# A change to a kernel

A Trainium2 kernel in raw Bass. Each change is traced through the code before it is run; then its result is given, and at the end why.

## The inputs

From the reference program:

~~~python
kernel_name = 'mk_conv_seq_d2_conv_nchw1024_d26d3c'
~~~

The reference program's inputs, by name, type and shape:

~~~text
x: float32 [2, 1024, 64, 64]
L0_conv_w1: float32 [256, 1024, 1, 1]
L0_conv_g1: float32 [256]
L0_conv_b1: float32 [256]
L0_conv_m1: float32 [256]
L0_conv_v1: float32 [256]
L0_conv_w_off: float32 [18, 256, 3, 3]
L0_conv_b_off: float32 [18]
L0_conv_w2: float32 [256, 256, 3, 3]
L0_conv_g2: float32 [256]
L0_conv_b2: float32 [256]
L0_conv_m2: float32 [256]
L0_conv_v2: float32 [256]
L0_conv_w3: float32 [1024, 256, 1, 1]
L0_conv_g3: float32 [1024]
L0_conv_b3: float32 [1024]
L0_conv_m3: float32 [1024]
L0_conv_v3: float32 [1024]
L1_conv_Wt: float32 [512, 1024]
L1_conv_Wp: float32 [512, 1024]
L1_conv_Wg: float32 [512, 1024]
L1_conv_Wz: float32 [1024, 512]
L1_conv_gn_w: float32 [1024]
L1_conv_gn_b: float32 [1024]
~~~

## The kernel

This version passes the check below. Parts that the changes do not touch are left out, as marked.

~~~python
import concourse.bass as bass
from concourse import mybir
import math
fp32 = mybir.dt.float32
f32r = mybir.dt.float32r
i32 = mybir.dt.int32
ALU = mybir.AluOpType
ACT = mybir.ActivationFunctionType
AX = mybir.AxisListType
IMGS, CIN, CMID, SIDE, CP = 2, 1024, 256, 64, 512
PIX = SIDE * SIDE
NPX = 512
CHUNKS = PIX // NPX
ALLC = IMGS * CHUNKS
ROWS = NPX // SIDE
TILES = NPX // 128
KIN, KMID, KCP = CIN // 128, CMID // 128, CP // 128
TAPS = 9
NOFF = 2 * TAPS
HEAD, FOOT = 128, 192
OFFM = 2 * 3 * NOFF
EPS = 1e-5
# ... lines 23 to 29 stand in the diff
UNITS = PAIRS * TAPS
PADS = sum((7 if w else 0) + (3 if w < TAPS else 0) for w in WIDE)
GD = 3
GROUPS = 3 * KCP
XR = 3
ZRING = 71
ZT = KIN * CHUNKS
def gathers(u):
    p, t = divmod(u, TAPS)
# ... lines 39 to 62 stand in the diff
            ends.append(n)
    return ends
# ... lines 65 to 72 stand in the diff
        eng.wait_ge(sem, value)
def product(nc, out, wh, wl, xh, xl, first, last):
    nc.tensor.matmul(out, wh, xh, start=first, stop=False)
    nc.tensor.matmul(out, wh, xl, start=False, stop=False)
    return nc.tensor.matmul(out, wl, xh, start=False, stop=last)
class Memory:
    def __init__(self, nc):
        self.nc = nc
        self.at = 8320
    def put(self, name, shape, dt=fp32, at=None):
        size = 4
        for n in shape[1:]:
            size *= n
        if at is None:
            at = self.at
            self.at += (size + 31) // 32 * 32
        return self.nc.alloc_sbuf_tensor_at(name, shape, dt, offset=at)
    def region(self, size):
        at = self.at
        self.at += size
        return at
def program(nc, d):
    m = Memory(nc)
    KB = 1024
    G_AT = m.region(24 * KB)
    G = [m.put(f"g{i}", [128, 4, CMID], at=G_AT + 4 * KB * i) for i in range(2 * GD)]
    A_AT = m.region(8 * KB)
    A = m.put("a", [128, 8, CMID], at=A_AT)
    AO_AT = m.region(2 * KB)
    AO = m.put("ao", [128, 2, CMID], at=AO_AT)
    TBL = [m.put(f"tbl{i}", [128, 2, TAPS, 6]) for i in range(3)]
    IDENT = m.put("ident", [128, 128])
# ... lines 105 to 111 left out
    TOT, COEF = [m.put(f"tot{i}", [128, 3]) for i in range(IMGS)], [m.put(f"coef{i}", [128, 3]) for i in range(IMGS)]
# ... lines 113 to 119 left out
    XH = [m.put(f"xh{i}", [128, 2, NPX], f32r, at=R2 + 4 * KB * (XR + i)) for i in range(XR)]
    XL = [m.put(f"xl{i}", [128, 2, NPX], f32r, at=R2 + 4 * KB * (2 * XR + i)) for i in range(XR)]
    R3 = m.region(54 * KB)
    W2H, W2L = (m.put(n, [128, KMID, VC], f32r, at=R3 + i * 18 * KB) for i, n in enumerate(("w2h", "w2l")))
    VB = [m.put(f"vb{i}", [128, TAPS, CMID], at=R3 + 36 * KB + 9 * KB * i) for i in range(2)]
    R5 = m.region(30 * KB)
    O1H = [m.put(f"o1h{i}", [128, KMID, ROWS + 2, SIDE], f32r, at=R5 + 5 * KB * i) for i in range(3)]
    O1L = [m.put(f"o1l{i}", [128, KMID, ROWS + 2, SIDE], f32r, at=R5 + 5 * KB * (3 + i)) for i in range(3)]
    O1F = m.put("o1f", [128, KMID, NPX])
    Y = [m.put(f"y{i}", [OFFM, ROWS, SIDE]) for i in range(3)]
    WO = m.put("wo", [128, 6, 54])
    WOA, WOB = m.put("woa", [128, 6, OFFM], f32r), m.put("wob", [128, 6, OFFM], f32r)
# ... lines 132 to 134 left out
    BASEI = m.put("basei", [128, IMGS, HALF, TAPS])
# ... lines 136 to 138 left out
    TAB = m.put("tab", [128, HALF, TAPS, 6])
    W1R = m.put("w1r", [128, KIN * CMID], at=G_AT)
    W2R = m.put("w2r", [128, KMID, VC], at=G_AT + 8 * KB)
    W3H, W3L = (m.put(n, [128, KMID, CIN], f32r, at=R1 + i * 8 * KB) for i, n in enumerate(("w3h", "w3l")))
    XF = m.put("xf", [128, KIN, NPX], at=R2)
    wl_at = [R2 + 16 * KB, R2 + 24 * KB] + [R3 + 8 * KB * i for i in range(6)] + [R5 + 40 * KB, R5 + 48 * KB, None, R5 + 60 * KB + 128]
    WLH = [m.put(f"wlh{i}", [128, KIN, 128], f32r, at=R2 + 32 * KB if at is None else at) for i, at in enumerate(wl_at)]
# ... lines 146 to 152 stand in the diff
    STAGE = [m.put(f"stage{i}", [128, 1024], at=at) for i, at in enumerate(STAGE_AT)]
    WZH, WZL = m.put("wzh", [128, KIN, KCP, 128], f32r, at=R1), m.put("wzl", [128, KIN, KCP, 128], f32r, at=G_AT)
    XB = [m.put(f"xb{i}", [128, 2, NPX], at=G_AT + 16 * KB + 4 * KB * i) for i in range(2)]
    TB = m.put("tb", [128, KCP, NPX], at=A_AT)
    YH, YL = (m.put(n, [128, KCP, NPX], f32r, at=R2 + 8 * KB * i) for i, n in enumerate(("yh", "yl")))
    UB = [m.put(f"ub{i}", [128, NPX], at=R5 + 32 * KB + 2 * KB * i) for i in range(2)]
    z_at = [at + 2 * KB * i for g in range(GROUPS) for at in (wl_at[g] or R2 + 32 * KB, wl_at[g] + 4 * KB if wl_at[g] else R5 + 56 * KB) for i in range(2)]
    z_at += [R5 + 2 * KB * i for i in range(16)] + [R5 + 36 * KB, R5 + 38 * KB, R3 + 48 * KB, R3 + 50 * KB, R3 + 52 * KB, AO_AT, STAGE_AT[0]]
    Z = [m.put(f"z{i}", [128, NPX], at=at) for i, at in enumerate(z_at)]
    ZST = m.put("zst", [128, CHUNKS * KIN, 6], at=STAGE_AT[0] + 2 * KB)
    XT = XB + [m.put(f"xt{i}", [128, 2, NPX], at=at + 4 * KB * (i % 4)) for i, at in enumerate([R1] * 4 + [G_AT] * 4 + [R2] * 4)]
    BANK = [nc.alloc_psum_tensor(f"bank{i}", [128, NPX], fp32) for i in range(8)]
    ACC, OB = BANK[0:2], BANK[0:2]
    RING = [BANK[i] for i in (2, 3, 4, 7)]
    YP, OP = BANK[5], BANK[6]
    TR = BANK[5:7]
    ZB = [BANK[i] for i in (2, 3, 4, 7, 5, 6)]
    PT, PM = BANK[0], BANK[1]
    used = []
    def sem(name):
        used.append(nc.alloc_semaphore(name))
        return used[-1]
    def sems(name, n):
        return [sem(f"{name}{i}") for i in range(n)]
    w1_in, w2_in = sems("w1_in", 4), sems("w2_in", KMID)
    wo_in, bn_in, tabc_in, cst_in = (sem(n) for n in ("wo_in", "bn_in", "tabc_in", "cst_in"))
    eps_set, std_done, bn_chain = sem("eps_set"), sem("std_done"), sem("bn_chain")
    bi_step = sem("bi_step")
    pad_set, zero_set, pad_out = sem("pad_set"), sem("zero_set"), sem("pad_out")
    w1h_done, w1l_done, woh_done, wol_done, w2h_done, w2l_done = (sem(n) for n in ("w1h_done", "w1l_done", "woh_done", "wol_done", "w2h_done", "w2l_done"))
    x_in, xh_done, xl_done, x_used = sems("x_in", XR), sem("xh_done"), sem("xl_done"), sem("x_used")
    o1_done, o1h_done, o1l_done, halo_h, halo_l = (sem(n) for n in ("o1_done", "o1h_done", "o1l_done", "halo_h", "halo_l"))
    v_done, v_ev, vb_out = sem("v_done"), sem("v_ev"), sems("vb_out", 2)
# ... lines 186 to 194 stand in the diff
    sums_set, tot_done, totp_done, coef_done = sem("sums_set"), sem("tot_done"), sem("totp_done"), sem("coef_done")
    t_in, u_done, u2_done, yh_done, yl_done = sem("t_in"), sem("u_done"), sem("u2_done"), sem("yh_done"), sem("yl_done")
    z_done, z_ev, y_used, stat_done, ag_done = sem("z_done"), sem("z_ev"), sem("y_used"), sem("stat_done"), sem("ag_done")
    dev_done = sem("dev_done")
    mu_done, var_done, fin_chain, fstd_done, fin_ready = sem("mu_done"), sem("var_done"), sem("fin_chain"), sem("fstd_done"), sem("fin_ready")
    xb_in, sum_done, o_done, out_done = sems("xb_in", len(XT)), sem("sum_done"), sem("o_done"), sems("out_done", 8)
    x_v = d["x"].rearrange("i (k p) n -> i p k n", p=128)
    out_v = d["out"].rearrange("i (k p) n -> i p k n", p=128)
    def stores(img):
        return 2 if WIDE[img] in (0, TAPS) and WIDE[img] else 3 if WIDE[img] else 1
    def vb_count(tiles, b):
        return 16 * sum(stores(i // (CHUNKS * TILES)) for i in range(b, tiles, 2))
    def halo_h_count(s):
        return 2 * sum(1 for i in range(s + 1) if i % CHUNKS)
    def halo_l_count(s):
        return 2 * (s + 1) + 2 * sum(1 for i in range(s + 1) if i % CHUNKS == CHUNKS - 1)
    def stage_count(w):
        return sum(1 for i in range(w + 1) if stage_slot(i) == stage_slot(w))
    def stage_slot(w):
        return w % 3 if w < 2 + GROUPS - 1 else 0
# ... lines 215 to 221 left out
        return sum(1 for i in range(j + 1) if x1_slot(i) == x1_slot(j))
# ... lines 223 to 227 left out
        at = 2 * (w - 2 - GROUPS)
# ... lines 229 to 233 left out
    with nc.Block() as block:
        @block.sync
        def _(sp):
            def load_x(i):
                s, q = divmod(i, 4)
                at_least(sp, xl_done, i - XR + 1)
                sp.dma_start(XIN[i % XR][:], x_v[s // CHUNKS][:, 2 * q:2 * q + 2, s % CHUNKS * NPX:(s % CHUNKS + 1) * NPX]).then_inc(x_in[i % XR], 16)
            def store_v(s, t):
# ... lines 242 to 252 left out
                if w < TAPS:
                    dst = d["vone"][img][HEAD:HEAD + (TAPS - w) * PIX].rearrange("(t r) c -> r t c", r=PIX)[px:px + 128]
                    sp.dma_start(dst, VB[b][:, w:TAPS, :]).then_inc(vb_out[b], 16)
            def stage(w):
                if stage_user(w) is not None:
                    sp.wait_ge(wl_done, stage_user(w) + 1)
                src = d["w3"][:, w * CIN:(w + 1) * CIN] if w < 2 else d["wl1"][:, (w - 2) * 1024:(w - 1) * 1024] if w < 2 + GROUPS else \
                    d["wz"][:, (w - 2 - GROUPS) * 1024:(w - 1 - GROUPS) * 1024]
                sp.dma_start(STAGE[stage_slot(w)][:], src).then_inc(st_in[stage_slot(w)], 16)
# ... lines 262 to 274 left out
            for dst, src in ((IDENT, "ident"), (ONES, "ones"), (GN, "gn")):
                sp.dma_start(dst[:], d[src]).then_inc(cst_in, 16)
            def pads():
                sp.wait_ge(pad_set, 1)
                for img in range(IMGS):
                    w = WIDE[img]
                    if w:
                        t, end = d["vwide"][img], w * PIX + HEAD
                        for dst in (t[0:HEAD, 0:CMID], t[0:HEAD - SIDE, CMID:2 * CMID], t[end:end + 96, 0:CMID], t[end + 96:end + FOOT, 0:CMID],
                                    t[end - SIDE:end, CMID:2 * CMID], t[end:end + 96, CMID:2 * CMID], t[end + 96:end + FOOT, CMID:2 * CMID]):
                            sp.dma_start(dst, AO[0:dst.shape[0], 0, :]).then_inc(pad_out, 16)
                    if w < TAPS:
                        t, end = d["vone"][img], (TAPS - w) * PIX + HEAD
                        for dst in (t[0:HEAD], t[end:end + 96], t[end + 96:end + FOOT]):
                            sp.dma_start(dst, AO[0:dst.shape[0], 0, :]).then_inc(pad_out, 16)
            def table(i):
# ... lines 291 to 299 stand in the diff
                if s == ALLC - 1:
                    for w in range(3):
                        stage(w)
                if s == ALLC:
                    stage(3)
                if s:
                    for t in range(TILES):
                        store_v(s - 1, t)
                        if s == ALLC and t < 3:
                            stage(4 + t)
                if s > 4 and s % 4 == 2:
                    table((s - 6) // 4)
            def load_xf(n, h):
                if n == 0:
                    sp.wait_ge(x_used, 4 * ALLC)
                else:
                    sp.wait_ge(x1l_done, KIN * (n - 1) + 4 * h + 4)
                    sp.wait_ge(x1_out[h], 16 * n)
                src = x_v[n // CHUNKS][:, 4 * h:4 * h + 4, n % CHUNKS * NPX:(n % CHUNKS + 1) * NPX]
                sp.dma_start(XF[:, 4 * h:4 * h + 4, :], src).then_inc(xf_in[h], 16)
            def load_acl(n, i):
                p = 2 * n + i // 2
                if n == 0 and i < 2:
# ... lines 323 to 344 stand in the diff
                sp.wait_ge(t_out, 16 * KCP * (zc + 1))
                at_least(sp, yl_done, KCP * zc)
# ... lines 347 to 383 stand in the diff
                sp.dma_start(XT[slot][:], d["x1"][j // 4][:, 2 * (j % 4):2 * (j % 4) + 2, :]).then_inc(xb_in[slot], 16)
            def store_out(i):
                n, k = i // KIN % CHUNKS, i % KIN
                sp.wait_ge(o_done, i + 1)
                at_least(sp, out_done[i % 8], 16 * (i // 8))
                sp.dma_start(out_v[i // (KIN * CHUNKS)][:, k, n * NPX:(n + 1) * NPX], Z[i % ZRING][:]).then_inc(out_done[i % 8], 16)
            for zc in range(1, CHUNKS + 1):
                load_t(zc)
            for h in range(2):
                sp.wait_ge(x1_out[h], 16 * ALLC)
# ... lines 394 to 413 left out
        def _(pool):
            nc.gpsimd.memset(AO[:], 0.0).then_inc(pad_set, 1)
            def load_tbl(p):
# ... lines 417 to 419 left out
                pool.dma_start(TBL[p % 3][:], d["tbl"][img][:, 2 * k:2 * k + 2]).then_inc(tbl_in[p % 3], 16)
            def store_acc(p):
                pool.wait_ge(fold_done, p + 1)
                pool.dma_start(d["acc"][p], AO[:]).then_inc(ao_out, 16)
            for u in range(UNITS):
                p, t = divmod(u, TAPS)
                img = p // (PAIRS // IMGS)
                if u == 0:
                    for b in range(2):
                        pool.wait_ge(vb_out[b], vb_count(TILES * CHUNKS, b))
# ... lines 430 to 432 left out
                if p == PAIRS // IMGS and t == 0:
                    for b in range(2):
                        pool.wait_ge(vb_out[b], vb_count(TILES * ALLC, b))
                if t == 0:
                    pool.wait_ge(tbl_in[p % 3], 16 * (p // 3 + 1))
                for i in range(2):
                    g, slot = 2 * (u % GD) + i, G[2 * (u % GD) + i]
                    if u >= GD:
                        pool.wait_ge(g_used[i], u - GD + 1)
                    at = TBL[p % 3][:].bitcast(i32)
                    if gathers(u) == 1:
                        pool.indirect_dma_start(slot[:].rearrange("p a c -> p (a c)"), None, d["vwide"][img],
                                                bass.IndirectOffsetOnAxis(ap=at[:, i, t, 0:1], axis=0)).then_inc(g_in[g], 16)
                    else:
                        for y in range(2):
                            pool.indirect_dma_start(slot[:, 2 * y:2 * y + 2, :].rearrange("p a c -> p (a c)"), None, d["vone"][img],
                                                    bass.IndirectOffsetOnAxis(ap=at[:, i, t, y:y + 1], axis=0)).then_inc(g_in[g], 16)
# ... lines 450 to 452 left out
                    if p + 2 < PAIRS:
                        load_tbl(p + 2)
            store_acc(PAIRS - 1)
        @block.scalar
        def _(act):
            def gather(u):
# ... lines 459 to 475 stand in the diff
                    act.wait_ge(x_used, 4 * ALLC)
                if w == 4:
                    act.wait_ge(v_done, 5 * TILES * ALLC)
                if w == 8:
                    for b in range(2):
                        act.wait_ge(vb_out[b], vb_count(TILES * ALLC, b))
# ... lines 482 to 484 left out
                if w == 1 + GROUPS:
                    act.wait_ge(wl_done, GROUPS)
                if w == 2 + GROUPS:
                    act.wait_ge(w3_done, KIN * ALLC)
                nc.scalar.activation(weight_high(w), STAGE[stage_slot(w)][:], ACT.Copy).then_inc(wh_done, 1)
            def x_high(i):
                act.wait_ge(x_in[i % XR], 16 * (i // XR + 1))
                at_least(act, x_used, i - XR + 1)
                nc.scalar.activation(XH[i % XR][:], XIN[i % XR][:], ACT.Copy).then_inc(xh_done, 1)
            def o1(s):
# ... lines 495 to 500 left out
                for k in range(KMID):
                    nc.scalar.activation(O1F[:, k, :], ACC[k][:], ACT.Relu, bias=BI1[:, k:k + 1], scale=SC1[:, k:k + 1]).then_inc(o1_done, 1)
                for k in range(KMID):
                    act.wait_ge(o1_done, KMID * s + k + 1)
                    nc.scalar.activation(O1H[r][:, k, 1:1 + ROWS, :], O1F[:, k, :].rearrange("p (r c) -> p r c", c=SIDE), ACT.Copy).then_inc(o1h_done, 1)
                if s % CHUNKS:
                    nc.scalar.activation(O1H[rp][:, :, ROWS + 1, :], O1F[:, :, 0:SIDE], ACT.Copy).then_inc(halo_h, 1)
                    act.wait_ge(o1h_done, KMID * s)
                    nc.scalar.activation(O1H[r][:, :, 0, :], O1H[rp][:, :, ROWS, :].bitcast(fp32), ACT.Copy).then_inc(halo_h, 1)
            def v_evict(s, t):
                tile = TILES * s + t
                at_least(act, vb_out[tile % 2], vb_count(tile, tile % 2))
                for j, (lo, hi) in enumerate(VGROUPS):
                    act.wait_ge(v_done, 5 * tile + j + 1)
                    nc.scalar.activation(VB[tile % 2][:].rearrange("p t c -> p (t c)")[:, lo:hi], RING[(5 * tile + j) % 4][:, 0:hi - lo], ACT.Copy).then_inc(v_ev, 1)
            for q in range(4):
                cols = slice(512 * q, 512 * q + 512)
                act.wait_ge(w1_in[q], 16)
                nc.scalar.activation(W1H[:, cols], W1R[:, cols], ACT.Copy).then_inc(w1h_done, 1)
                if q < XR:
# ... lines 521 to 526 left out
            for s in range(ALLC + 2):
                if s < ALLC:
                    for i in range(4 * s + XR, min(4 * s + XR + 4, 4 * ALLC)):
                        x_high(i)
                if s == 0:
                    for k in range(KMID):
                        act.wait_ge(w2_in[k], 16)
                        nc.scalar.activation(W2H[:, k, :], W2R[:, k, :], ACT.Copy).then_inc(w2h_done, 1)
                    act.wait_ge(wo_in, 32)
                    act.wait_ge(zero_set, 1)
                    nc.scalar.activation(WOA[:, :, 0:54], WO[:], ACT.Copy)
                    nc.scalar.activation(WOB[:, :, 0:54], WO[:], ACT.Copy).then_inc(woh_done, 1)
                    act.wait_ge(bn_chain, 9)
# ... lines 540 to 567 stand in the diff
                act.wait_ge(tr_done, TILES * (n + 1))
                for k in range(KMID):
                    nc.scalar.activation(TR[k][:], TR[k][:], ACT.Relu, bias=BI2[:, k:k + 1], scale=SC2[:, k:k + 1]).then_inc(o2_done, 1)
                if n == 0:
                    act.wait_ge(op_done, ALLC)
                at_least(act, w3_done, KIN * n)
                for k in range(KMID):
                    act.wait_ge(o2_done, KMID * n + k + 1)
                    nc.scalar.activation(O2H[:, k, :], TR[k][:], ACT.Copy).then_inc(o2h_done, 1)
            def x1(n, k):
                act.wait_ge(xr_done, KIN * n + k + 1)
                nc.scalar.activation(XF[:, k, :], XF[:, k, :], ACT.Relu, bias=BI3[:, k:k + 1]).then_inc(x1_done, 1)
            def x1_high(n, k):
                if n and k < KIN - 1:
                    act.wait_ge(k_done, (KIN - 1) * (n - 1) + k + 1)
                elif n:
                    act.wait_ge(mm_done, GROUPS * n)
                act.wait_ge(x1_done, KIN * n + k + 1)
                nc.scalar.activation(X1H[:, k, :], XF[:, k, :], ACT.Copy).then_inc(x1h_done, 1)
            def g_evict(j):
                act.wait_ge(mm_done, 3 * j + 1)
                at_least(act, ppg_done, j)
                if j == 0:
                    for b in range(2):
                        act.wait_ge(vb_out[b], vb_count(TILES * ALLC, b))
                n = j % (CHUNKS * KCP)
                nc.scalar.activation(GS[:], RING[3 * j % 4][:], ACT.Copy, accum_out=GSUM[j // (CHUNKS * KCP)][:, n:n + 1]).then_inc(gs_done, 1)
            def t_evict(j):
# ... lines 596 to 601 stand in the diff
                    gather(u)
            def y_scale(zc, k):
                img = zc // CHUNKS
                act.wait_ge(t_in, 16 * (zc + 1))
                act.wait_ge(coef_done, img + 1)
                at_least(act, u2_done, KCP * zc + k - 1)
                nc.scalar.activation(UB[k % 2][:], TB[:, k, :], ACT.Identity, bias=COEF[img][:, 1:2], scale=COEF[img][:, 2:3]).then_inc(u_done, 1)
            def y_high(zc, k):
                act.wait_ge(u2_done, KCP * zc + k + 1)
                if zc == 0 and k == 0:
                    for h in range(2):
                        act.wait_ge(x1_out[h], 16 * ALLC)
                    act.wait_ge(x1l_done, KIN * ALLC)
                if zc and k < KCP - 1:
                    act.wait_ge(y_used, (KCP - 1) * (zc - 1) + k + 1)
                elif zc:
                    act.wait_ge(z_done, KIN * zc)
                nc.scalar.activation(YH[:, k, :], TB[:, k, :], ACT.Identity, bias=COEF[zc // CHUNKS][:, 0:1]).then_inc(yh_done, 1)
            o2(0)
            for k in range(KIN):
# ... lines 622 to 627 stand in the diff
                n = c + 1
                for q in range(10):
                    if q == 0 and c:
                        t_evict(KCP * c - 1)
                    if q % 3 == 0:
                        g_evict(KCP * c + q // 3)
                    if q % 3 == 2:
                        t_evict(KCP * c + q // 3)
                    if c == 0 and q == 3:
                        for w in range(10, 2 + GROUPS):
                            split_high(w)
                    if n < ALLC and q == 4:
                        o2(n)
                    if n < ALLC and q >= 6:
# ... lines 642 to 647 stand in the diff
                        for k in range(KCP):
                            y_high(0, k)
                    if n == ALLC and q in (3, 5, 6, 7):
                        split_high(2 + GROUPS + (3, 5, 6, 7).index(q))
                if n < ALLC:
# ... lines 653 to 658 stand in the diff
                    act.wait_ge(out_done[(i - ZRING) % 8], 16 * ((i - ZRING) // 8 + 1))
                nc.scalar.activation(Z[i % ZRING][:], ZB[i % 6][:], ACT.Copy).then_inc(z_ev, 1)
            def fin_std(img):
                act.wait_ge(var_done, img + 1)
                nc.scalar.activation(FIN[img][:, 4:5], PM[:, 2 * img + 1:2 * img + 2], ACT.Sqrt, scale=1.0 / 128, bias=EPSC[:]).then_inc(fstd_done, 1)
            def fin(i):
                act.wait_ge(sum_done, i + 1)
                nc.scalar.activation(Z[i % ZRING][:], Z[i % ZRING][:], ACT.Identity, bias=FB[i // ZT][:, i % KIN:i % KIN + 1]).then_inc(o_done, 1)
# ... lines 667 to 677 left out
                    fin(i - ZT - FIN_LAG)
            for i in range(ZT - FIN_LAG, ZT):
                fin(i)
            fin_std(1)
            for i in range(ZT, IMGS * ZT):
# ... lines 683 to 761 stand in the diff
                nc.vector.tensor_tensor(weight_low(w), STAGE[stage_slot(w)][:], weight_high(w).bitcast(fp32), ALU.subtract).then_inc(wl_done, 1)
            def x_low(i):
                v.wait_ge(xh_done, i + 1)
                nc.vector.tensor_tensor(XL[i % XR][:], XIN[i % XR][:], XH[i % XR][:].bitcast(fp32), ALU.subtract).then_inc(xl_done, 1)
            def o1_low(s):
# ... lines 767 to 782 left out
            def tables(i):
                img, h = divmod(i, 2)
                count = TAB_OPS * i
                def link(ins):
                    nonlocal count
                    count += 1
                    ins.then_inc(tab_chain, 1)
# ... lines 790 to 835 left out
            for sc, bn in ((SC1, BN1), (SC2, BN2), (SC3, BN3)):
                nc.vector.tensor_tensor(sc[:], sc[:], bn[:, 0, :], ALU.mult).then_inc(bn_chain, 1)
            for i, (sc, bi, bn) in enumerate(((SC1, BI1, BN1), (SC2, BI2, BN2), (SC3, BI3, BN3))):
                v.wait_ge(bn_chain, 4 + i if i == 0 else 6)
                nc.vector.tensor_tensor(bi[:], sc[:], bn[:, 2, :], ALU.mult).then_inc(bi_step, 1)
# ... lines 841 to 843 left out
            for s in range(ALLC + 2):
# ... lines 845 to 866 left out
                if s >= 2:
                    at = (s - 2) % 4 * TILES
                    v.wait_ge(op_done, s - 1)
                    nc.vector.tensor_copy(OFFS[:, at:at + TILES, :], OP[:, 0:TILES * NOFF].rearrange("p (t o) -> p t o", o=NOFF)).then_inc(off_done, 1)
# ... lines 871 to 876 left out
            def o2_low(n):
                for k in range(KMID):
                    v.wait_ge(o2h_done, KMID * n + k + 1)
                    nc.vector.tensor_tensor(O2L[:, k, :], TR[k][:], O2H[:, k, :].bitcast(fp32), ALU.subtract).then_inc(o2l_done, 1)
            def residual(n, k):
                v.wait_ge(w3_done, KIN * n + k + 1)
                v.wait_ge(xf_in[k // 4], 16 * (n + 1))
                nc.vector.scalar_tensor_tensor(out=XF[:, k, :], in0=OB[k % 2][:], scalar=SC3[:, k:k + 1], in1=XF[:, k, :],
                                               op0=ALU.mult, op1=ALU.add).then_inc(xr_done, 1)
            def x1_low(n, k):
                v.wait_ge(x1h_done, KIN * n + k + 1)
                nc.vector.tensor_tensor(X1L[:, k, :], XF[:, k, :], X1H[:, k, :].bitcast(fp32), ALU.subtract).then_inc(x1l_done, 1)
            def taylor(j):
# ... lines 890 to 894 left out
                nc.vector.tensor_tensor_reduce(out=GS[:], in0=p[:], in1=GS[:], scale=1.0, scalar=SUMS[img][:, 0, o:o + 1], op0=ALU.mult,
                                               op1=ALU.add, accum_out=SUMS[img][:, 0, o:o + 1]).then_inc(pg_done, 1)
                v.wait_ge(pg_done, j + 1)
                nc.vector.tensor_tensor_reduce(out=GS[:], in0=p[:], in1=GS[:], scale=1.0, scalar=SUMS[img][:, 1, o:o + 1], op0=ALU.mult,
                                               op1=ALU.add, accum_out=SUMS[img][:, 1, o:o + 1]).then_inc(ppg_done, 1)
# ... lines 900 to 904 left out
            def coefficients(img):
                v.wait_ge(totp_done, img + 1)
                for i in range(3):
                    ins = nc.vector.tensor_scalar(COEF[img][:, i:i + 1], PT[:, 3 * img + i:3 * img + i + 1], ALPHA2[i], None, ALU.mult)
                ins.then_inc(coef_done, 1)
            def y_square(zc, k):
                v.wait_ge(u_done, KCP * zc + k + 1)
                nc.vector.tensor_tensor(TB[:, k, :], UB[k % 2][:], TB[:, k, :], ALU.mult).then_inc(u2_done, 1)
            def y_low(zc, k):
                v.wait_ge(yh_done, KCP * zc + k + 1)
                nc.vector.scalar_tensor_tensor(out=YL[:, k, :], in0=TB[:, k, :], scalar=COEF[zc // CHUNKS][:, 0:1], in1=YH[:, k, :].bitcast(fp32),
                                               op0=ALU.add, op1=ALU.subtract).then_inc(yl_done, 1)
# ... lines 917 to 958 left out
            def fin_mean(img):
# ... lines 960 to 963 left out
                nc.vector.tensor_scalar(f[:, 2:3], PM[:, 2 * img:2 * img + 1], 1.0 / 128, None, ALU.mult).then_inc(fin_chain, 1)
# ... lines 965 to 967 left out
                nc.vector.tensor_tensor(f[:, 3:4], f[:, 3:4], f[:, 3:4], ALU.mult).then_inc(fin_chain, 1)
                v.wait_ge(fin_chain, 6 * img + 3)
                nc.vector.tensor_tensor(f[:, 3:4], f[:, 3:4], f[:, 1:2], ALU.add).then_inc(dev_done, 1)
            def fin_scale(img):
# ... lines 972 to 975 left out
                nc.vector.tensor_scalar(FA[img][:], GN[:, 0, :], f[:, 5:6], None, ALU.mult).then_inc(fin_chain, 1)
                v.wait_ge(fin_chain, 6 * img + 5)
                nc.vector.tensor_scalar(FB[img][:], FA[img][:], f[:, 2:3], None, ALU.mult).then_inc(fin_chain, 1)
# ... lines 979 to 981 left out
            def add_x1(i):
                j, k = i // 2, i % KIN
                v.wait_ge(xb_in[x1_slot(j)], 16 * x1_count(j))
                nc.vector.scalar_tensor_tensor(out=Z[i % ZRING][:], in0=Z[i % ZRING][:], scalar=FA[i // ZT][:, k:k + 1], in1=XT[x1_slot(j)][:, i % 2, :],
                                               op0=ALU.mult, op1=ALU.add).then_inc(sum_done, 1)
# ... lines 987 to 1010 left out
        def _(pe):
            def conv1(s, q):
# ... lines 1013 to 1018 left out
                for kk in range(2):
                    k = 2 * q + kk
                    for c in range(KMID):
                        at = k * CMID + 128 * c
                        last = product(nc, ACC[c][:], W1H[:, at:at + 128], W1L[:, at:at + 128], XH[i % XR][:, kk, :], XL[i % XR][:, kk, :], k == 0, k == KIN - 1)
                last.then_inc(x_used, 1)
            def taps(s, t):
# ... lines 1026 to 1031 left out
                for j, (lo, hi) in enumerate(VGROUPS):
                    count = 5 * tile + j
                    at_least(pe, v_ev, count - 3)
                    for k in range(KMID):
# ... lines 1036 to 1039 left out
                        last = nc.tensor.matmul(out, ol, W2H[:, k, lo:hi], start=False, stop=k == KMID - 1)
                    last.then_inc(v_done, 1)
            def offsets(s):
# ... lines 1043 to 1048 left out
                for i in range(6):
# ... lines 1050 to 1052 left out
                    last = nc.tensor.matmul(YP[0:OFFM, :], WOB[:, i, :], O1L[r][:, k, rows, :], start=False, stop=i == 5)
                last.then_inc(yp_done, 1)
            def select(s):
                pe.wait_ge(ys_done, s + 1)
                at_least(pe, off_done, s)
                for t in range(TILES):
                    for dx in range(3):
                        last = nc.tensor.matmul(OP[:, t * NOFF:(t + 1) * NOFF], Y[dx][:].rearrange("p r c -> p (r c)")[:, 128 * t:128 * t + 128],
                                                SEL[:, dx, :], start=dx == 0, stop=dx == 2)
                last.then_inc(op_done, 1)
# ... lines 1063 to 1074 left out
                    select(s - 2)
                if 1 <= s <= ALLC:
                    taps(s - 1, 3)
            def transposes(n, i):
                if n == 0 and i == 0:
                    pe.wait_ge(cst_in, 48)
# ... lines 1081 to 1089 stand in the diff
                    pe.wait_ge(wl_done, 2)
                    pe.wait_ge(o1_done, KMID * ALLC)
                if o == 0:
                    pe.wait_ge(o2l_done, KMID * (n + 1))
                if n == CHUNKS + 1 and o == 0:
                    pe.wait_ge(coef_done, 1)
                at_least(pe, xr_done, KIN * n + o - 1)
                for k in range(KMID):
                    last = product(nc, OB[o % 2][:], W3H[:, k, 128 * o:128 * o + 128], W3L[:, k, 128 * o:128 * o + 128], O2H[:, k, :], O2L[:, k, :], k == 0, k == KMID - 1)
                last.then_inc(w3_done, 1)
            def ring_free(j):
                if j >= 4:
                    pe.wait_ge((gs_done, ppg_done, ts_done)[(j - 4) % 3], (j - 4) // 3 + 1)
            def project(c, q, k):
                wh, wl = WLH[q][:, k, :], WLL[q][:, k, :]
                return product(nc, RING[(GROUPS * c + q) % 4][:], wh, wl, X1H[:, k, :], X1L[:, k, :], k == 0, k == KIN - 1)
# ... lines 1106 to 1108 left out
            for i in range(TILES):
# ... lines 1110 to 1112 left out
            for c in range(ALLC):
                n = c + 1
                for q in range(10):
# ... lines 1116 to 1118 left out
                    for k in range(KIN):
                        if q == 0:
                            pe.wait_ge(x1l_done, KIN * c + k + 1)
                        last = project(c, q, k)
                    last.then_inc(mm_done, 1)
# ... lines 1124 to 1162 left out
            for zc in range(ALLC):
                if zc == 0:
                    for j in range(GROUPS * ALLC, GROUPS * ALLC + 4):
                        ring_free(j)
                    pe.wait_ge(o2l_done, KMID * ALLC)
                for m in range(KIN):
                    i = KIN * zc + m
                    if zc == 0 and m % 2 == 0:
                        pe.wait_ge(wl_done, 2 + GROUPS + m // 2 + 1)
                    if m in (0, KIN - 2):
                        z_pair(zc, i)
                    elif m not in (1, KIN - 1):
                        at_least(pe, z_ev, i - 5)
                        for k in range(KCP):
                            last = z_product(i, k)
                        last.then_inc(z_done, 1)
# ... lines 1179 to 1238 left out
~~~

## The check

Each version is built for the chip and then run in the instruction-level simulator with its race detector on. The run must end, and the outputs must be finite and agree with the reference within bounds. A version can fail by a data race, a semaphore race, a deadlock, NaN or inf, wrong values, a read of memory that it has not written, or a refusal by the build. The simulator fills memory that was never written with NaN and refuses most reads of bytes that still belong to an earlier tile.

## Change 1, to the kernel above

~~~diff
--- before.py
+++ after.py
@@ -23,7 +23,7 @@
 VC = TAPS * CMID
 VGROUPS = [(j * 512, min(VC, j * 512 + 512)) for j in range(5)]
 HALF = PIX // 256
-WIDE = (TAPS, 3)
+WIDE = (TAPS, 6)
 GAMMA = 0.0001
 ALPHA2 = [(math.sqrt((2.0 * GAMMA) ** o / math.factorial(o) * math.exp(-2.0 * GAMMA))) ** 2 for o in range(3)]
 PAIRS = IMGS * PIX // 256
@@ -39,24 +39,25 @@
     return 1 if t < WIDE[p // (PAIRS // IMGS)] else 2
 def gather_count(u):
     return sum(gathers(v) for v in range(u % GD, u + 1, GD))
-def both_act(p):
-    return p % 2 == 1
-def prod_count(i, u):
-    return u + 1 if i else sum(both_act(v // TAPS) for v in range(u + 1))
+ALONE = 4
+def shared(p):
+    return p >= ALONE
+def prod_count(u):
+    return u + 1 - ALONE * TAPS
 def corner(u, c):
     return 2 + (c if gathers(u) == 1 else (0, 2, 1, 3)[c])
 def f_points():
     ends, n = [], 0
     for s in range(ALLC + 2):
         for point in range(7):
-            if s == 9 and point >= 3 or 10 <= s <= 16 or s == 17 and point == 0:
+            if s == 9 and point in (4, 6) or 10 <= s <= 16 and point in (1, 3, 5, 6) or s == 17 and point < 6:
                 n += 1
             ends.append(n)
     return ends
 def p_points(start):
     ends, n = [], start
     for c in range(ALLC):
-        total = 18 if n < UNITS // 2 else 16
+        total = 18
         first = n
         for q in range(10):
             n = min(UNITS, first + total * (q + 1) // 10)
@@ -65,8 +66,6 @@
 F_ENDS = f_points()
 P_ENDS = p_points(F_ENDS[-1])
 TAB_OPS = 22
-LAG = 2
-D_ENDS = [UNITS if i and P_ENDS[i - 1] == UNITS else n - LAG for i, n in enumerate(P_ENDS)]
 FIN_LAG = 4
 def at_least(eng, sem, value):
     if value > 0:
@@ -146,7 +145,7 @@
     WLL = [m.put(f"wll{i}", [128, KIN, 128], f32r, at=R5 + 56 * KB if at is None else at + 4 * KB) for i, at in enumerate(wl_at)]
     TS = m.put("ts", [128, NPX], at=R3 + 48 * KB)
     GS = m.put("gs", [128, NPX], at=R3 + 50 * KB)
-    ACL = [m.put(f"acl{i}", [128, CMID], at=R3 + 52 * KB + KB * i) for i in range(2)]
+    ACL = [m.put(f"acl{i}", [128, CMID], at=at) for i, at in enumerate((R3 + 52 * KB, R3 + 53 * KB, A_AT + 2 * KB, A_AT + 3 * KB))]
     X1H, X1L = (m.put(n, [128, KIN, NPX], f32r, at=R5 + 16 * KB * i) for i, n in enumerate(("x1h", "x1l")))
     O2H, O2L = (m.put(n, [128, KMID, NPX], f32r, at=R5 + 32 * KB + 4 * KB * i) for i, n in enumerate(("o2h", "o2l")))
     STAGE_AT = [R5 + 68 * KB + 128, R5 + 60 * KB + 128, R5 + 64 * KB + 128]
@@ -186,9 +185,9 @@
     yp_done, y_done, ys_done, op_done, off_done = (sem(n) for n in ("yp_done", "y_done", "ys_done", "op_done", "off_done"))
     tab_chain, tab_done, tab_out = sem("tab_chain"), sem("tab_done"), sem("tab_out")
     tbl_in, g_in, g_used = sems("tbl_in", 3), sems("g_in", 2 * GD), sems("g_used", 2)
-    prod_done, a_done, fold_step, fold_done, ao_out = sems("prod_done", 2), sem("a_done"), sem("fold_step"), sem("fold_done"), sem("ao_out")
+    prod_done, a_done, fold_step, fold_done, ao_out = sem("prod_done"), sems("a_done", 2), sem("fold_step"), sem("fold_done"), sem("ao_out")
     st_in, wh_done, wl_done = sems("st_in", 3), sem("wh_done"), sem("wl_done")
-    acl_in, tr_done, o2_done, o2h_done, o2l_done = sems("acl_in", 2), sem("tr_done"), sem("o2_done"), sem("o2h_done"), sem("o2l_done")
+    acl_in, tr_done, o2_done, o2h_done, o2l_done = sems("acl_in", TILES), sem("tr_done"), sem("o2_done"), sem("o2h_done"), sem("o2l_done")
     xf_in, w3_done, xr_done, x1_done, x1_out = sems("xf_in", 2), sem("w3_done"), sem("xr_done"), sem("x1_done"), sems("x1_out", 2)
     x1h_done, x1l_done, k_done, mm_done = sem("x1h_done"), sem("x1l_done"), sem("k_done"), sem("mm_done")
     gs_done, pg_done, ppg_done, ts_done, t_out = sem("gs_done"), sem("pg_done"), sem("ppg_done"), sem("ts_done"), sem("t_out")
@@ -291,9 +290,11 @@
                 img, h = divmod(i, 2)
                 sp.wait_ge(tab_done, i + 1)
                 sp.dma_start(d["tbl"][img][:, HALF * h:HALF * h + HALF], TAB[:]).then_inc(tab_out, 16)
+            for i in range(XR, 2 * XR):
+                load_x(i)
             for s in range(ALLC + 1):
                 if s < ALLC:
-                    for i in range(4 * s + XR, min(4 * s + XR + 4, 4 * ALLC)):
+                    for i in range(4 * s + 2 * XR, min(4 * s + 2 * XR + 4, 4 * ALLC)):
                         load_x(i)
                 if s == 0:
                     pads()
@@ -323,22 +324,14 @@
                     for b in range(2):
                         sp.wait_ge(vb_out[b], vb_count(TILES * ALLC, b))
                 sp.wait_ge(ao_out, 16 * (p + 1))
-                at_least(sp, tr_done, TILES * n + i - 1)
-                sp.dma_start(ACL[i % 2][:], d["acc"][p][:, i % 2, :]).then_inc(acl_in[i % 2], 16)
-            def store_x1(n, h):
-                sp.wait_ge(x1_done, KIN * n + 4 * h + 4)
-                sp.dma_start(d["x1"][n][:, 4 * h:4 * h + 4, :], XF[:, 4 * h:4 * h + 4, :]).then_inc(x1_out[h], 16)
-            def store_t(j):
-                sp.wait_ge(ts_done, j + 1)
-                sp.dma_start(d["t"][j // KCP][:, j % KCP, :], TS[:]).then_inc(t_out, 16)
+                at_least(sp, tr_done, TILES * (n - 1) + i + 1)
+                sp.dma_start(ACL[i][:], d["acc"][p][:, i % 2, :]).then_inc(acl_in[i], 16)
             for h in range(2):
                 load_xf(0, h)
             for i in range(4):
                 load_acl(0, i)
             for w in range(7, 9):
                 stage(w)
-            for h in range(2):
-                store_x1(0, h)
             for w in range(9, 12):
                 stage(w)
             def load_t(zc):
@@ -347,37 +340,23 @@
                 sp.dma_start(TB[:], d["t"][zc]).then_inc(t_in, 16)
             for c in range(ALLC):
                 n = c + 1
-                if c:
-                    store_t(KCP * c - 1)
+                if c == 0:
+                    stage(12)
                 if n < ALLC:
                     for h in range(2):
                         load_xf(n, h)
-                    for i in range(2):
+                    for i in range(TILES):
                         load_acl(n, i)
                 else:
                     sp.wait_ge(fold_done, PAIRS)
                     sp.wait_ge(ao_out, 16 * PAIRS)
+                    sp.wait_ge(tr_done, TILES * ALLC)
                     load_t(0)
-                    stage(2 + GROUPS)
+                    for w in range(2 + GROUPS, 6 + GROUPS):
+                        stage(w)
                 if c == 0:
-                    stage(12)
                     table(3)
-                store_t(KCP * c)
-                if n < ALLC:
-                    for i in range(2, 4):
-                        load_acl(n, i)
-                if c == 0:
                     stage(13)
-                store_t(KCP * c + 1)
-                if n < ALLC:
-                    store_x1(n, 0)
-                else:
-                    for w in range(3 + GROUPS, 6 + GROUPS):
-                        stage(w)
-                store_t(KCP * c + 2)
-                if n < ALLC:
-                    store_x1(n, 1)
-            store_t(KCP * ALLC - 1)
             def load_x1(j):
                 slot = x1_slot(j)
                 at_least(sp, sum_done, 2 * x1_before(j))
@@ -459,17 +438,12 @@
                 p, t = divmod(u, TAPS)
                 if t == 0:
                     act.wait_ge(tbl_in[p % 3], 16 * (p // 3 + 1))
-                for i in ((0, 1) if both_act(p) else (1,)):
-                    slot = G[2 * (u % GD) + i]
-                    act.wait_ge(g_in[2 * (u % GD) + i], 16 * gather_count(u))
-                    for c in range(4):
-                        w = corner(u, c)
-                        ins = nc.scalar.activation(slot[:, c, :], slot[:, c, :], ACT.Copy, scale=TBL[p % 3][:, i, t, w:w + 1])
-                    ins.then_inc(prod_done[i], 1)
-            def f_gather(s, point):
-                end = F_ENDS[7 * s + point]
-                for u in range(F_ENDS[7 * s + point - 1] if s or point else 0, end):
-                    gather(u)
+                slot = G[2 * (u % GD) + 1]
+                act.wait_ge(g_in[2 * (u % GD) + 1], 16 * gather_count(u))
+                for c in range(4):
+                    w = corner(u, c)
+                    ins = nc.scalar.activation(slot[:, c, :], slot[:, c, :], ACT.Copy, scale=TBL[p % 3][:, 1, t, w:w + 1])
+                ins.then_inc(prod_done, 1)
             def split_high(w):
                 act.wait_ge(st_in[stage_slot(w)], 16 * stage_count(w))
                 if w == 0:
@@ -540,28 +514,21 @@
                 if s == ALLC:
                     for w in range(4):
                         split_high(w)
-                f_gather(s, 0)
                 if s < ALLC:
                     o1(s)
-                f_gather(s, 1)
                 back, tiles = 2 <= s, 1 <= s <= ALLC
                 if tiles:
                     v_evict(s - 1, 0)
-                f_gather(s, 2)
                 if tiles:
                     v_evict(s - 1, 1)
-                f_gather(s, 3)
                 if back:
                     act.wait_ge(yp_done, s - 1)
                     at_least(act, op_done, s - 2)
                     nc.scalar.activation(Y[1][:], YP[0:OFFM, :].rearrange("p (r c) -> p r c", c=SIDE), ACT.Copy).then_inc(y_done, 1)
-                f_gather(s, 4)
                 if tiles:
                     v_evict(s - 1, 2)
-                f_gather(s, 5)
                 if tiles:
                     v_evict(s - 1, 3)
-                f_gather(s, 6)
             for w in range(4, 6):
                 split_high(w)
             def o2(n):
@@ -596,6 +563,12 @@
                 act.wait_ge(mm_done, 3 * j + 3)
                 at_least(act, t_out, 16 * j)
                 nc.scalar.activation(TS[:], RING[(3 * j + 2) % 4][:], ACT.Copy).then_inc(ts_done, 1)
+            def store_t(j):
+                act.wait_ge(ts_done, j + 1)
+                act.dma_start(d["t"][j // KCP][:, j % KCP, :], TS[:]).then_inc(t_out, 16)
+            def store_x1(n, h):
+                act.wait_ge(x1_done, KIN * n + 4 * h + 4)
+                act.dma_start(d["x1"][n][:, 4 * h:4 * h + 4, :], XF[:, 4 * h:4 * h + 4, :]).then_inc(x1_out[h], 16)
             def p_gather(c, q):
                 i = 10 * c + q
                 for u in range(P_ENDS[i - 1] if i else F_ENDS[-1], P_ENDS[i]):
@@ -622,6 +595,8 @@
                 x1(0, k)
             for k in range(KIN):
                 x1_high(0, k)
+            for h in range(2):
+                store_x1(0, h)
             for w in range(6, 10):
                 split_high(w)
             for c in range(ALLC):
@@ -642,6 +617,12 @@
                         x1(n, 2 * (q - 6))
                         x1(n, 2 * (q - 6) + 1)
                     p_gather(c, q)
+                    if q == 0 and c:
+                        store_t(KCP * c - 1)
+                    if q % 3 == 2:
+                        store_t(KCP * c + q // 3)
+                    if n < ALLC and q in (7, 9):
+                        store_x1(n, (q - 7) // 2)
                     if n == ALLC and q == 4:
                         for k in range(KCP):
                             y_scale(0, k)
@@ -653,6 +634,7 @@
                     for k in range(KIN):
                         x1_high(n, k)
             t_evict(KCP * ALLC - 1)
+            store_t(KCP * ALLC - 1)
             def z_evict(i):
                 act.wait_ge(z_done, i + 1)
                 if i >= ZRING:
@@ -683,79 +665,72 @@
                 fin(i)
         @block.vector
         def _(v):
-            def gather_wide(u, i, t, p):
-                slot = G[2 * (u % GD) + i][:].rearrange("p a c -> p (a c)")
-                acc = A[:, 4 * i:4 * i + 4, :].rearrange("p a c -> p (a c)")
+            def add_products(u, t, p):
+                slot = G[2 * (u % GD) + 1][:].rearrange("p a c -> p (a c)")
+                acc = A[:, 4:8, :].rearrange("p a c -> p (a c)")
                 if t == 0:
                     return
-                v.wait_ge(prod_done[i], prod_count(i, u))
+                v.wait_ge(prod_done, prod_count(u))
                 if t == 1:
                     at_least(v, fold_done, p)
-                    first = G[2 * ((u - 1) % GD) + i][:].rearrange("p a c -> p (a c)")
-                    nc.vector.tensor_tensor(acc, first, slot, ALU.add).then_inc(g_used[i], 2)
+                    first = G[2 * ((u - 1) % GD) + 1][:].rearrange("p a c -> p (a c)")
+                    nc.vector.tensor_tensor(acc, first, slot, ALU.add).then_inc(g_used[1], 2)
                 else:
-                    v.wait_ge(g_used[i], u)
-                    nc.vector.tensor_tensor(acc, acc, slot, ALU.add).then_inc(g_used[i], 1)
-            def corner_sum(u, c, t, p):
-                slot, w = G[2 * (u % GD)], corner(u, c)
-                acc, scale = A[:, c % 2, :], TBL[p % 3][:, 0, t, w:w + 1]
-                steps = 3 * (p // 2 * TAPS + t)
+                    v.wait_ge(g_used[1], u)
+                    nc.vector.tensor_tensor(acc, acc, slot, ALU.add).then_inc(g_used[1], 1)
+            def corner_sum(u, i, c, t, p):
+                slot, w = G[2 * (u % GD) + i], corner(u, c)
+                acc, scale = A[:, 4 * i + c % 2, :], TBL[p % 3][:, i, t, w:w + 1]
+                if c == 0:
+                    v.wait_ge(g_in[2 * (u % GD) + i], 16 * gather_count(u))
                 if t == 0 and c < 2:
                     at_least(v, fold_done, p)
-                    nc.vector.tensor_scalar(acc, slot[:, c, :], scale, None, ALU.mult).then_inc(a_done, 1)
+                    nc.vector.tensor_scalar(acc, slot[:, c, :], scale, None, ALU.mult).then_inc(a_done[i], 1)
                     return
                 if c == 1:
-                    v.wait_ge(g_used[0], u)
+                    v.wait_ge(g_used[i], u)
                 else:
-                    v.wait_ge(a_done, steps + (0, None, 1, 2)[c])
+                    at_least(v, a_done[i], 3 * u + (0, None, 1, 2)[c])
                 ins = nc.vector.scalar_tensor_tensor(out=acc, in0=slot[:, c, :], scalar=scale, in1=acc, op0=ALU.mult, op1=ALU.add)
                 if c < 3:
-                    ins.then_inc(a_done, 1)
+                    ins.then_inc(a_done[i], 1)
                 else:
-                    ins.then_inc(g_used[0], 1)
+                    ins.then_inc(g_used[i], 1)
             def gather(u):
                 p, t = divmod(u, TAPS)
-                if both_act(p):
-                    for i in range(2):
-                        gather_wide(u, i, t, p)
+                if t == 0:
+                    v.wait_ge(tbl_in[p % 3], 16 * (p // 3 + 1))
+                if shared(p):
+                    for c in range(4):
+                        corner_sum(u, 0, c, t, p)
+                    add_products(u, t, p)
                 else:
-                    if t == 0:
-                        v.wait_ge(tbl_in[p % 3], 16 * (p // 3 + 1))
-                    v.wait_ge(g_in[2 * (u % GD)], 16 * gather_count(u))
-                    corner_sum(u, 0, t, p)
-                    corner_sum(u, 1, t, p)
-                    gather_wide(u, 1, t, p)
-                    corner_sum(u, 2, t, p)
-                    corner_sum(u, 3, t, p)
+                    for c in range(4):
+                        for i in range(2):
+                            corner_sum(u, i, c, t, p)
                 if t == TAPS - 1:
                     fold(p, u)
             def fold(p, u):
-                steps = 3 * p + p // 2
                 if p == 0:
                     v.wait_ge(pad_out, 16 * PADS)
                 at_least(v, ao_out, 16 * p)
+                v.wait_ge(a_done[0], 3 * u + 3)
+                v.wait_ge(g_used[0], u + 1)
+                nc.vector.tensor_tensor(AO[:, 0, :], A[:, 0, :], A[:, 1, :], ALU.add)
                 v.wait_ge(g_used[1], u + 1)
-                if both_act(p):
-                    v.wait_ge(g_used[0], u + 1)
-                    nc.vector.tensor_tensor(A[:, 0:2, :], A[:, 0:2, :], A[:, 2:4, :], ALU.add).then_inc(fold_step, 1)
-                nc.vector.tensor_tensor(A[:, 4:6, :], A[:, 4:6, :], A[:, 6:8, :], ALU.add).then_inc(fold_step, 1)
-                if both_act(p):
-                    v.wait_ge(fold_step, fold_steps(p) - 1)
+                if shared(p):
+                    nc.vector.tensor_tensor(A[:, 4:6, :], A[:, 4:6, :], A[:, 6:8, :], ALU.add).then_inc(fold_step, 1)
+                    v.wait_ge(fold_step, p + 1 - ALONE)
                 else:
-                    v.wait_ge(g_used[0], u + 1)
-                    v.wait_ge(a_done, 3 * TAPS * (p // 2 + 1))
-                nc.vector.tensor_tensor(AO[:, 0, :], A[:, 0, :], A[:, 1, :], ALU.add)
-                v.wait_ge(fold_step, fold_steps(p))
+                    v.wait_ge(a_done[1], 3 * u + 3)
                 nc.vector.tensor_tensor(AO[:, 1, :], A[:, 4, :], A[:, 5, :], ALU.add).then_inc(fold_done, 1)
-            def fold_steps(p):
-                return sum(2 if both_act(i) else 1 for i in range(p + 1))
             def f_gather(s, point):
                 i = 7 * s + point
-                for u in range(max(F_ENDS[i - 1] - LAG, 0) if i else 0, max(F_ENDS[i] - LAG, 0)):
+                for u in range(F_ENDS[i - 1] if i else 0, F_ENDS[i]):
                     gather(u)
             def p_gather(c, q):
                 i = 10 * c + q
-                for u in range(D_ENDS[i - 1] if i else F_ENDS[-1] - LAG, D_ENDS[i]):
+                for u in range(P_ENDS[i - 1] if i else F_ENDS[-1], P_ENDS[i]):
                     gather(u)
             def split_low(w):
                 v.wait_ge(wh_done, w + 1)
@@ -1081,9 +1056,9 @@
                     pe.wait_ge(off_done, ALLC)
                 if i == 0:
                     at_least(pe, o2l_done, KMID * n)
-                pe.wait_ge(acl_in[i % 2], 16 * (2 * n + i // 2 + 1))
+                pe.wait_ge(acl_in[i], 16 * (n + 1))
                 for k in range(KMID):
-                    last = nc.tensor.transpose(TR[k][:, 128 * i:128 * i + 128], ACL[i % 2][:, 128 * k:128 * k + 128], IDENT[:])
+                    last = nc.tensor.transpose(TR[k][:, 128 * i:128 * i + 128], ACL[i][:, 128 * k:128 * k + 128], IDENT[:])
                 last.then_inc(tr_done, 1)
             def expand(n, o):
                 if n == 0 and o == 0:
~~~

### Trace

1. Hunks in order.
 - `WIDE` becomes (9, 6), touching `gathers`, `pads`, `stores` and `vb_count`.
 - `both_act` becomes `shared(p)`, p >= 4; `prod_count`, `f_points` and `p_points` change; `LAG` and `D_ENDS` go.
 - `ACL` grows to four tiles, two of them at A_AT + 2 KB and A_AT + 3 KB.
 - `prod_done` is one semaphore, `a_done` two, `acl_in` four.
 - Sync: `load_x` runs three further ahead, `load_acl` has a new bound, stage order moves, and `store_t`/`store_x1` go to the Scalar queue.
 - Scalar: `f_gather` goes, and `gather` handles only i = 1.
 - Vector: `corner_sum` takes i; `fold` is rewritten.
 - TensorE: transposes use `ACL[i]` and `acl_in[i]`.

2. Unit counts. PAIRS = 32, UNITS = 288. F: s=9 gives points 4 and 6 (2), s=10..16 give 4 each (28), s=17 gives 6. The total is 36 = ALONE*TAPS. P then adds 18 per c: c=0 ends at 54, c=13 at 288. Scalar starts at unit 36, exactly the first shared unit, and increments `prod_done` once per unit, so `prod_count(36)` = 1 and `prod_count(287)` = 252. The counts agree.

3. Does Vector order its accumulators? In `corner_sum`, each unit gives `a_done[i]` three increments (c=0,1,2) and `g_used[i]` one.
 - u=0: c0 and c1 write rows 4i and 4i+1; c2 waits 1, c3 waits 2.
 - u=1: c0 waits `a_done` 3, which is c2 of u=0; c1 waits `g_used` 1, which is c3 of u=0.
 - u=9, t=0: c0 and c1 wait `fold_done` 1, after the fold's reads.
 - u=287, i=0: c0 waits 861 = 3*287, right because i=0 uses `corner_sum` for every unit. For i=1 the sequence stops at u=35 with 108.

 Every read-after-write on Vector thus carries a wait, which the Trainium skill's Vector page demands, since its drain alone does not protect one.

4. `add_products`, p=4: `g_used[1]` stands at 36. t=0 returns; t=1 waits `prod_count(37)` = 2 and `fold_done` 4, writes rows 4..7 and adds 2, giving 38; t=2 waits 38. Pool at u=39 needs 37, so the missing increment at t=0 does not stall it.

5. `fold`: p=0 waits `a_done[0]` 27, `g_used[0]` 9, `g_used[1]` 9, `a_done[1]` 27. For p=4, `fold_step` waits 1; for p=31, 28, one per shared pair. The first `AO` write carries no increment, but Vector is strict FIFO and the second write increments `fold_done`. `ao_out` 16*p guards the overwrite.

6. Who else uses A rows 2 and 3? `W2R` runs from G_AT + 8 KB for 18432 bytes, to G_AT + 26 KB = A_AT + 2 KB, where `ACL[2]` begins. Vector now touches rows 0, 1 and 4..7 only. `TB` covers all eight rows; `load_t(0)` comes after `fold_done` 32 and the added `tr_done` 64, so the last transposes have finished reading. The reuse holds.

7. `load_acl(n, i)` waits `tr_done` 4(n-1)+i+1, precisely the transpose that read `ACL[i]`; TensorE waits `acl_in[i]` 16(n+1). For n=0 the bound is not positive, and i<2 keeps the `vb_out` wait since VB1 covers R3+45..54 KB.

8. Is the pair folded in time? At c, n=c+1 needs p up to 2c+3, i.e. 18c+36 units, the total when c starts: no slack, but sufficient. Pool must issue `store_acc(2c+3)` within the next pair, or, for the last pair (c=14), right after its last unit. At c=0, q=3 Scalar needs `stage(13)`, which sits behind `load_acl(1, 3)`. After q=2 Vector has finished units up to 40, so Pool may reach u=43 (t=7). The exact t of the store is left out; any t up to 7 serves.

9. `load_x`: at s, i reaches 4s+9 and waits `xl_done` 4s+7, thus `x_low(4s+6)`. Would this block `store_v(s-1, 0)` in a cycle with `v_evict`? `x_high(4s+6)` already precedes `v_evict(s-1, 0)` on Scalar and needs `x_used` 4s+4; conv1 must therefore precede the eviction anyway. At s=8 sync needs `x_low(38)`, before the first gather at s=9. XIN slot i%3 was read by `x_low(i-3)`, which the wait covers.

10. Scalar stores. `t_evict(4c+q//3)` comes before its `store_t` in the same q; the next eviction waits `t_out` 16*j, already issued. j=4c+3 goes out at the next q=0, j=63 after the loop. `store_x1` at q=7 follows x1 k=0..3, at q=9 follows k=7. `load_xf` waits `x1_out`. Both are plain HWDGE copies from Scalar, and own-engine data is guarded by `ts_done` and `x1_done`.

11. WIDE 6. Image 1 still has both buffers, so PADS = 17 and `stores(1)` = 3; t=6,7,8 take two gathers, counted in `gather_count` and reordered by `corner`. Index construction and DRAM shapes are left out.

12. Loss of LAG. Vector at (c, q) now needs Scalar's units of the same (c, q). Scalar's earlier work there waits on `xr_done` (q>=6) and, at c=0 q=3, through `stage(13)` on `wl_done` 13. If Vector issued `residual` or `split_low(12)` after `p_gather`, a cycle would arise; lines 917 to 958 are left out, so no order is claimed. Pool's need of vector unit u-3 (u-2 at t=3 of a shared pair) is met by earlier points, each with at most two units.

13. Weighing. No printed line gives a race, a wrong count or an overlap. The riskiest new access is `ACL[2]`/`ACL[3]` in A's rows, closed by `sp.wait_ge(tr_done, TILES * ALLC)` before `load_t(0)`. The chief remaining danger is a deadlock in the unseen Vector order. The forecast is a pass.

Verdict before the run: it passes the check (chance of passing: 77 in 100).

### Result

The version failed with a data race.

~~~text
RaceCondition: Single-core race (core 0)
WRITE(z66_242) without proper synchronization with prior op READ(ts_154) that updates t_out to 1024, but this WRITE only waited on t_out >= 1008. The prior op is SDMA packets on HWDGE queue of Activation (qActDynamicHW) engines 0,1,2,3,4,5,6,7,8,9,10,11,12,13,14,15 (#95 on engine 0).
Prior Instruction I-8159 : ACT DMACopy wait:S[ts_done]>=64 out=[dt.float32@t15_set+1536:[[2048, 128], [1, 512]]] in=[dt.float32@ts_154_set:[[512, 128], [1, 512]]] queue=qActDynamicHW mode=Copy oob_is_err=True cce_op=AluOpType.bypass single_packet=False ant_dge_precooked=True  update:S[t_out]+=16
Current Instruction I-8525 : ACT Activation wait:S[z_done]>=67 out=[dt.float32@z66_242_set:[[512, 128], [1, 512]]] in=[dt.float32@bank2_set:[[512, 128], [1, 512]], 0, 1, 0] func=ActivationFunctionType.Copy  update:S[z_ev]++1
~~~

## Trying a fix

`z66_242` and `ts_154` are one piece of SBUF: entry 66 of `z_at` is R3 + 48 KB, where `TS` lies. The write is `z_evict(66)`, with z_done >= 67. The read is `store_t(63)`, with ts_done >= 64, which brings t_out to 1024. Scalar last waited for t_out in `t_evict(63)`, at 16*63 = 1008, and only issues that store. Before the change the store stood on the sync queue ahead of `load_t(1)`; a later write in one ring follows an earlier read, so Scalar's `t_in` wait in `y_scale` covered it. Moving `store_t` to `act.dma_start` lost that. A repair has to supply t_out 1024 before the write; `z_evict` is nearest to it. `store_x1` needs nothing: `load_xf` and `y_high` wait for `x1_out`.

~~~diff
--- before.py
+++ after.py
@@ -637,4 +637,6 @@
             store_t(KCP * ALLC - 1)
             def z_evict(i):
+                if i == 66:
+                    act.wait_ge(t_out, 16 * KCP * ALLC)
                 act.wait_ge(z_done, i + 1)
                 if i >= ZRING:
~~~

The added wait asks for 16*4*16 = 1024, exactly what 64 stores give, so the whole read of `TS` has ended before Z[66] is written. It cannot deadlock: Scalar issued `store_t(63)` earlier, and that store waits only for `ts_done` 64. Later rounds of the ring inherit the wait. Z[67] and Z[68] reuse `GS` and `ACL`, whose readers are compute instructions already waited for. The remaining risk is a later race in the left-out lines. Chance of passing: 90 in 100.

The patched version passed the check.

The run confirms that the added wait removes the race, and no second fault showed behind it; the patched version was not run on a chip. The patch cures the fault. All of the change stays, the stores on Scalar's queue included, and all it gives up is that `z_evict(66)` may no longer run beside the last store.

## Why change 1 failed

The deciding rule, from the Trainium skill's DMA page, is that the reads of a DMA on the sync or Activation queue are known to have ended only by its full semaphore count, or by a later DMA that completes on the same queue of the same engine. Before the change that second order protected `TS`: its store and the later loads of `TB` shared one queue and, with 128 partitions on each side, the same 16 engines. Queue order does not run from the Activation queue's reads to the sync queue's loads, and of the `load_t` calls only `load_t(15)` waits for `t_out` 1024.

On a chip the order is missing too, but 67 products (`z_done` 67) lie between; whether bytes would be lost is not run.

The trace in hindsight. Step 10 went wrong: "own-engine data is guarded by `ts_done` and `x1_done`". Those semaphores guard only the store's input. Nobody asked who next writes `TS` after the last store, where no later `t_evict` waits on `t_out`. Step 6 asked about shared bytes only for A rows, and step 13's "No printed line gives a race, a wrong count or an overlap" is false, since the printed lines hold this race; its riskiest access was `TS`, not `ACL[2]`/`ACL[3]`, and its forecast of a pass fell with it.

`z_at` prints `R3 + 48 * KB`, and `TS` prints `at=R3 + 48 * KB`. Comparing the two, then setting the 1008 that `t_evict(63)` waits for against 1024, would have shown it. The removed `store_t(KCP * ALLC - 1)` on sync, just before the `load_t` loop, was the order that went with the old queue.

The remaining danger of steps 12 and 13, a deadlock in Vector's order, did not appear: the patched version keeps that order and ran to the end.

To carry over. When a DMA moves between the sync and Activation queues, find the next writer of its source buffer, aliases included, and, unless that writer is itself a DMA on the new queue that moves the shared bytes on the same engines, check that it comes after a wait for that DMA's full semaphore count, or for the full count of a later DMA on the new queue that runs on the same engines. A later DMA on the old queue may have supplied the order.
